# A change to a kernel

A Trainium2 kernel in Tile for eight cores. Each change is traced through the code before it is run; then its result is given, and at the end why.

## The inputs

From the reference program:

~~~python
kernel_name = 'mk_decoder_preln_d1_seqx_r4_4f6002'
~~~

The reference program's inputs, by name, type and shape, before any split over the cores:

~~~text
x: bfloat16 [4, 512, 256]
ctx_1024: bfloat16 [4, 64, 256]
L0_attn_Wq: bfloat16 [256, 256]
L0_attn_bq: bfloat16 [256]
L0_attn_Wk: bfloat16 [256, 256]
L0_attn_bk: bfloat16 [256]
L0_attn_Wv: bfloat16 [256, 256]
L0_attn_bv: bfloat16 [256]
L0_attn_Wo: bfloat16 [256, 256]
L0_attn_bo: bfloat16 [256]
L0_xattn_Wq: bfloat16 [256, 256]
L0_xattn_bq: bfloat16 [256]
L0_xattn_Wk: bfloat16 [256, 256]
L0_xattn_bk: bfloat16 [256]
L0_xattn_Wv: bfloat16 [256, 256]
L0_xattn_bv: bfloat16 [256]
L0_xattn_Wo: bfloat16 [256, 256]
L0_xattn_bo: bfloat16 [256]
L0_ffn_gate_w: bfloat16 [256, 32]
L0_ffn_shared_gate_w: bfloat16 [256, 512]
L0_ffn_shared_up_w: bfloat16 [256, 512]
L0_ffn_shared_down_w: bfloat16 [512, 256]
L0_ffn_routed_gate_w: bfloat16 [32, 256, 512]
L0_ffn_routed_up_w: bfloat16 [32, 256, 512]
L0_ffn_routed_down_w: bfloat16 [32, 512, 256]
~~~

## The kernel

This version passes the check below.

~~~python
import numpy as np
from concourse import bass, mybir
from concourse.kernels.custom_comms.mesh import tile_mesh_allgather_device
bf = mybir.dt.bfloat16
f16 = mybir.dt.float16
f32 = mybir.dt.float32
i32 = mybir.dt.int32
u32 = mybir.dt.uint32
ALU = mybir.AluOpType
ACT = mybir.ActivationFunctionType
AX = mybir.AxisListType
GROUPS = [list(range(8))]
BIG = 20000.0
CAP = 128
def input_shard_spec():
    return {
        "x": (("core_a", "core_b"), None, None),
        "ctx_1024": (("core_a", "core_b"), None, None),
    }
def _tables():
    p = np.arange(128)
    h = np.zeros((128, 348), np.float16)
    e = np.arange(32)
    h[:, 316:348] = 1024 * (e % 4) + 128 * (e // 4)
    h[:, 0:128] = np.eye(128)
    h[:, 128:160] = np.arange(32)
    h[:, 160:168] = np.arange(8)[None, :] * 128 + p[:, None]
    h[112:, 185] = BIG
    h[:, 188:316] = np.arange(1, 129)
    koh = np.zeros((16, 512), np.float16)
    blkind = np.zeros((128, 4, 128), np.float16)
    for kt in range(4):
        row = 8 * (kt // 2) + p // 16
        koh[row, kt * 128 + p] = 1
        blkind[p, kt, row] = 1
    koh[0] = 1
    q = np.arange(256)
    blkq = 8 * (q // 128) + (q % 128) // 16
    pen = (-BIG * (np.arange(16)[:, None] > blkq[None, :])).astype(np.float16)
    g = np.zeros((128, 128 + 512 + 256 + 8), np.float16)
    g[:, 0:128] = p[:, None] < p[None, :]
    g[:, 128:640] = blkind.reshape(128, 512)
    g[:16, 640:896] = pen < 0
    g[:, 896:904] = p[:, None] // 16 == np.arange(8)[None, :]
    core = np.zeros((8, 128, 9), np.float32)
    core[:, :, 0:8] = np.arange(8)[None, :] <= np.arange(8)[:, None, None]
    core[:, :, 8] = 4.0 * np.arange(8)[:, None]
    sel = np.zeros((16, 8, 128), np.float16)
    for i in range(16):
        sel[i, i // 2, 64 * (i % 2):64 * (i % 2) + 64] = 1
    return {"sel": sel, "first": h, "second": g, "koh": koh, "pen": pen, "core": core}
def kernel(tc, ins, outs):
    nc = tc.nc
    V, S, G, PE, SP = nc.vector, nc.scalar, nc.gpsimd, nc.tensor, nc.sync
    out = outs[0]
    T = {k: nc.inline_tensor(v, name="tb_" + k) for k, v in _tables().items()}
    with (
        tc.sbuf_pool(name="cst", bufs=1) as cp,
        tc.sbuf_pool(name="wk", bufs=2) as wk,
        tc.psum_pool(name="ps", bufs=3) as pp,
    ):
        def bank(tag, dt=f32):
            bufs = {"a": 2, "b": 2, "c": 2, "o0": 1, "o1": 1}[tag]
            n = 512 if dt == f32 else 1024
            return pp.tile([128, n], dt, name="bk" + tag, tag=tag, bufs=bufs)
        def load(name, shape, dt, src, eng=None):
            tl = cp.tile(shape, dt, name=name)
            (eng or SP).dma_start(out=tl[:], in_=src)
            return tl
        S.preload_act_table_set("exp_and_others")
        warm = cp.tile([128, 512], f16, name="warm")
        V.memset(warm[:], 0.0)
        wps = bank("b")
        for i in range(9):
            PE.matmul(wps[:], lhsT=warm[:, 0:128], rhs=warm[:], start=True, stop=True)
        X = cp.tile([128, 2, 2, 256], bf, name="X")
        xv = ins["x"][0].rearrange("(t p two) d -> p t two d", t=2, two=2)
        W = {}
        def load_w(a, m, eng):
            W[a, m] = load(f"w_{a}{m}", [128, 2, 256], bf, ins[f"L0_{a}_{m}"].rearrange("(c p) i -> p c i", p=128), eng)
        SP.dma_start(out=X[:, 0], in_=xv[:, 0])
        first = load("first", [128, 348], f16, T["first"][:], S)
        base32 = first[:, 316:348]
        SP.dma_start(out=X[:, 1], in_=xv[:, 1])
        load_w("attn", "Wk", S)
        load_w("attn", "Wq", SP)
        load_w("attn", "Wv", S)
        ident16 = first[:, 0:128]
        iota32 = first[:, 128:160]
        tokid = first[:, 160:168]
        negz = first[:, 184:186]
        iota128 = first[:, 188:316]
        ident32 = cp.tile([128, 128], f32, name="ident32")
        V.tensor_copy(ident32[:], ident16)
        identb = cp.tile([128, 128], bf, name="identb")
        G.tensor_copy(identb[:], ident16)
        bcol = {}
        for a in ("attn", "xattn"):
            for m in ("bk", "bq", "bv"):
                tb = cp.tile([128, 2], bf, name=f"bb_{a}{m}")
                G.dma_start(out=tb[:], in_=ins[f"L0_{a}_{m}"].rearrange("(c p) -> p c", p=128))
                tl = cp.tile([128, 2], f32, name=f"b_{a}{m}")
                G.tensor_scalar_mul(tl[:], tb[:], 0.25 if m == "bq" else 1.0)
                bcol[a, m] = tl
        brow = {}
        for a in ("attn", "xattn"):
            tl = cp.tile([128, 256], bf, name=f"bo_{a}")
            G.dma_start(out=tl[:], in_=ins[f"L0_{a}_bo"][:].partition_broadcast(128))
            brow[a] = tl
        Qp = cp.tile([128, 2, 8, 256], f16, name="Qp")
        Kst = cp.tile([128, 8, 512], f16, name="Kst")
        V.memset(Qp[64:128, 0], 0.0)
        G.memset(Qp[0:64, 1], 0.0)
        for e in range(2):
            SP.dma_start(out=Qp[64 * e:64 * e + 16, e], in_=T["pen"][:].unsqueeze(1).broadcast_to((16, 8, 256)))
            SP.dma_start(out=Kst[64 * e:64 * e + 16], in_=T["koh"][:].unsqueeze(1).broadcast_to((16, 8, 512)))
        sel = cp.tile([128, 8, 128], f16, name="sel")
        G.memset(sel[:], 0.0)
        SP.dma_start(out=sel[0:16], in_=T["sel"][:])
        nmt = cp.tile([128, 2, 128], f16, name="nmt")
        G.memset(nmt[:], 0.0)
        NM = cp.tile([128, 2, 8, 128], f16, name="NM")
        G.memset(NM[:], 0.0)
        negz32 = cp.tile([128, 2], f32, name="negz32")
        G.tensor_copy(negz32[:], negz)
        def stats(src):
            n = len(src)
            st = wk.tile([128, n, 6], f32, name=f"st{n}", bufs=4)
            mv = wk.tile([128, n, 2], f32, name=f"mv{n}", bufs=4)
            for t in range(n):
                V.bn_stats(st[:, t, :], src[t])
                V.bn_aggr(mv[:, t, :], st[:, t, :])
            yield mv
            ve = wk.tile([128, n], f32, name=f"ve{n}", bufs=4)
            V.tensor_scalar(ve[:], mv[:, :, 1], 1e-5, 256.0, ALU.add, ALU.mult)
            y = wk.tile([128, n], f32, name=f"ry{n}", bufs=4)
            V.tensor_scalar(y[:].bitcast(i32), ve[:].bitcast(i32), -0.5, 1597463007.0, ALU.mult, ALU.add)
            a = wk.tile([128, n], f32, name=f"ra{n}", bufs=4)
            for c in (3.0, 12.0):
                if n == 1:
                    V.scalar_tensor_tensor(a[:], y[:], ve[:], y[:], ALU.mult, ALU.mult)
                else:
                    V.tensor_tensor(a[:], y[:], ve[:], ALU.mult)
                    V.tensor_tensor(a[:], a[:], y[:], ALU.mult)
                V.scalar_tensor_tensor(y[:], a[:], -c, y[:], ALU.add, ALU.mult)
            return mv, y
        def layernorm(src, h):
            mv, r = yield from stats(src)
            for t in range(len(src)):
                V.tensor_scalar(h[:, t, :], src[t], mv[:, t, 0:1], r[:, t:t + 1], ALU.subtract, ALU.mult)
            return mv, r
        def weight_t(a, m, scale=1.0):
            wt = cp.tile([128, 2, 256], bf, name=f"wt_{a}{m}")
            ps = bank("b", bf)
            for ic in range(2):
                for oc in range(2):
                    PE.transpose(ps[:, ic * 256 + oc * 128: ic * 256 + oc * 128 + 128], W[a, m][:, oc, ic * 128:(ic + 1) * 128], identb[:])
            S.activation(wt[:].rearrange("p c o -> p (c o)"), ps[:, 0:512], ACT.Copy, scale=scale)
            return wt
        WkT = weight_t("attn", "Wk")
        WqT = weight_t("attn", "Wq", 0.25)
        WvT = weight_t("attn", "Wv")
        hT = [cp.tile([128, 2, 2, 2, 128], f16, name=f"h1T{z}") for z in range(2)]
        for t in range(2):
            h1 = wk.tile([128, 2, 256], f32, name="h1")
            for _ in layernorm([X[:, t, 0], X[:, t, 1]], h1):
                pass
            ps = bank("a")
            for ic in range(2):
                for two in range(2):
                    PE.transpose(ps[:, (2 * ic + two) * 128:(2 * ic + two + 1) * 128], h1[:, two, ic * 128:(ic + 1) * 128], ident32[:])
            p4 = ps[:].rearrange("p (c w q) -> p c (w q)", c=2, w=2)
            S.activation(hT[0][:, :, t].rearrange("p c w q -> p c (w q)"), p4, ACT.Copy)
            V.tensor_tensor(hT[1][:, :, t].rearrange("p c w q -> p c (w q)"), p4, hT[0][:, :, t].rearrange("p c w q -> p c (w q)"), ALU.subtract)
        par = PE.partition_id() % 2
        kd = nc.dram_tensor("kd", [2, 128, 3, 512], f16)
        qd = nc.dram_tensor("qd", [2, 128, 3, 256], f16)
        khl = cp.tile([128, 2, 3, 512], f16, name="khl")
        qhl = cp.tile([128, 2, 3, 256], f16, name="qhl")
        for oc in range(2):
            psk = bank("b")
            for t in range(2):
                n = 0
                for ic in range(2):
                    for hl in range(2):
                        PE.matmul(psk[:, t * 256:(t + 1) * 256], lhsT=WkT[:, ic, oc * 128:(oc + 1) * 128], rhs=hT[hl][:, ic, t].rearrange("p w q -> p (w q)"), start=n == 0, stop=n == 3)
                        n += 1
            psq = bank("a")
            n = 0
            for ic in range(2):
                for hl in range(2):
                    PE.matmul(psq[:, 0:256], lhsT=WqT[:, ic, oc * 128:(oc + 1) * 128], rhs=hT[hl][:, ic, :, bass.ds(par, 1), :].rearrange("p t o q -> p t (o q)"), start=n == 0, stop=n == 3)
                    n += 1
            S.activation(khl[:, oc, 0], psk[:], ACT.Identity, bias=bcol["attn", "bk"][:, oc:oc + 1])
            S.activation(qhl[:, oc, 1], psq[:, 0:256], ACT.Identity, bias=bcol["attn", "bq"][:, oc:oc + 1])
            V.scalar_tensor_tensor(khl[:, oc, 1], psk[:], bcol["attn", "bk"][:, oc:oc + 1], khl[:, oc, 0], ALU.add, ALU.subtract)
            V.tensor_copy(khl[:, oc, 2], khl[:, oc, 0])
            V.scalar_tensor_tensor(qhl[:, oc, 0], psq[:, 0:256], bcol["attn", "bq"][:, oc:oc + 1], qhl[:, oc, 1], ALU.add, ALU.subtract)
            V.tensor_copy(qhl[:, oc, 2], qhl[:, oc, 1])
            SP.dma_start(out=kd[oc], in_=khl[:, oc])
            SP.dma_start(out=qd[oc], in_=qhl[:, oc])
        for oc in range(2):
            for e in range(2):
                SP.dma_start(out=Kst[64 * e + 16:64 * e + 64, 4 * oc:4 * oc + 4], in_=kd[oc].rearrange("(i e d) r f -> e (d r) i f", e=2, d=16)[e])
            for e in range(2):
                SP.dma_start(out=Qp[64 * e + 16:64 * e + 64, e, 4 * oc:4 * oc + 4], in_=qd[oc].rearrange("(i e d) r f -> e (d r) i f", e=2, d=16)[e])
        pid = SP.partition_id()
        Xo = cp.tile([128, 2, 1, 256], bf, name="Xo")
        SP.dma_start(out=Xo[:], in_=xv[:, :, bass.ds(pid % 2, 1), :])
        second = load("second", [128, 904], f16, T["second"][:])
        tri16 = second[:, 0:128]
        blkind = second[:, 128:640].rearrange("p (k b) -> p k b", k=4)
        cmask = second[:, 640:896]
        hmask = second[:, 896:904]
        load_w("attn", "Wo", SP)
        load_w("xattn", "Wk", SP)
        load_w("xattn", "Wv", SP)
        ctxs = load("ctxs", [64, 256], bf, ins["ctx_1024"][0])
        load_w("xattn", "Wq", SP)
        load_w("xattn", "Wo", SP)
        gatew = load("gatew", [128, 2, 32], bf, ins["L0_ffn_gate_w"].rearrange("(c p) e -> p c e", p=128))
        core = load("core", [128, 9], f32, T["core"][bass.ds(pid, 1)].rearrange("o p t -> (o p) t"))
        rle = core[:, 0:8]
        c4 = core[:, 8:9]
        sg = load("sg", [128, 2, 512], bf, ins["L0_ffn_shared_gate_w"].rearrange("(c p) e -> p c e", p=128))
        su = load("su", [128, 2, 512], bf, ins["L0_ffn_shared_up_w"].rearrange("(c p) e -> p c e", p=128))
        sd = load("sd", [128, 4, 256], bf, ins["L0_ffn_shared_down_w"].rearrange("(c p) e -> p c e", p=128))
        rg = load("rg", [128, 4, 2, 512], bf, ins["L0_ffn_routed_gate_w"][bass.ds(pid * 4, 4)].rearrange("e (c p) i -> p e c i", p=128))
        ru = load("ru", [128, 4, 2, 512], bf, ins["L0_ffn_routed_up_w"][bass.ds(pid * 4, 4)].rearrange("e (c p) i -> p e c i", p=128))
        rd = load("rd", [128, 4, 4, 256], bf, ins["L0_ffn_routed_down_w"][bass.ds(pid * 4, 4)].rearrange("e (c p) i -> p e c i", p=128))
        Va = cp.tile([128, 4, 16, 17], f16, name="Va")
        G.memset(Va[:, :, :, 16:17], 1.0)
        for t in range(2):
            psv = bank("a")
            for two in range(2):
                n = 0
                for ic in range(2):
                    for hl in range(2):
                        PE.matmul(psv[:, two * 256:(two + 1) * 256], lhsT=hT[hl][:, ic, t, two, :], rhs=WvT[:, ic, :], start=n == 0, stop=n == 3)
                        n += 1
            V.tensor_copy(Va[:, 2 * t:2 * t + 2, :, 0:16], psv[:].rearrange("p (t h d) -> p t h d", t=2, h=16))
        psb = bank("a")
        for kt in range(4):
            PE.matmul(psb[:, 0:272], lhsT=blkind[:, kt, :], rhs=Va[:, kt].rearrange("p h d -> p (h d)"), start=kt == 0, stop=kt == 3)
        Vb = cp.tile([128, 272], f16, name="Vb")
        S.activation(Vb[:], psb[:, 0:272], ACT.Copy)
        SV = cp.tile([128, 2, 272], f32, name="SV")
        for t in range(2):
            pss = bank("a")
            PE.matmul(pss[:, 0:272], lhsT=cmask[:, t * 128:(t + 1) * 128], rhs=Vb[:], start=True, stop=True)
            S.activation(SV[:, t, :], pss[:, 0:272], ACT.Copy)
        def out_const(a, wt):
            bvb = cp.tile([128, 2, 128], bf, name="bvb" + a)
            for ic in range(2):
                G.tensor_scalar(bvb[:, ic, :], ones16[:], bcol[a, "bv"][:, ic:ic + 1], None, ALU.mult)
            ps = bank("c")
            for ic in range(2):
                PE.matmul(ps[:, 0:256], lhsT=bvb[:, ic, :], rhs=wt[:, ic, :], start=ic == 0, stop=ic == 1)
            r = cp.tile([128, 256], f32, name="oc" + a)
            V.tensor_tensor(r[:], ps[:, 0:256], brow[a][:], ALU.add)
            return r
        ones16 = cp.tile([128, 128], f16, name="ones16")
        G.memset(ones16[:], 1.0)
        WoT = weight_t("attn", "Wo")
        XkT = weight_t("xattn", "Wk")
        XvT = weight_t("xattn", "Wv")
        XqT = weight_t("xattn", "Wq", 0.25)
        XoT = weight_t("xattn", "Wo")
        oc1 = out_const("attn", WoT)
        oc2 = out_const("xattn", XoT)
        xb = cp.tile([128, 2, 256], f32, name="xb")
        for t in range(2):
            G.tensor_tensor(xb[:, t], Xo[:, t, 0], oc1[:], ALU.add)
        cT = cp.tile([128, 2, 2, 64], bf, name="cT")
        psc = bank("b", bf)
        for ic in range(2):
            PE.transpose(psc[:, ic * 64:ic * 64 + 64], ctxs[:, ic * 128:(ic + 1) * 128], identb[0:64, 0:64])
        for r in range(2):
            V.tensor_copy(cT[:, :, r, :], psc[:, 0:128].rearrange("p (c k) -> p c k", c=2))
        psk = bank("b")
        for oc in range(2):
            for ic in range(2):
                PE.matmul(psk[:, oc * 64:oc * 64 + 64], lhsT=XkT[:, ic, oc * 128:(oc + 1) * 128], rhs=cT[:, ic, 0, :], start=ic == 0, stop=ic == 1)
        k2s = cp.tile([128, 2, 2, 64], f16, name="k2s")
        K2 = cp.tile([128, 2, 2, 8, 64], f16, name="K2")
        for oc in range(2):
            S.activation(k2s[:, 0, oc], psk[:, oc * 64:oc * 64 + 64], ACT.Identity, bias=bcol["xattn", "bk"][:, oc:oc + 1])
            V.scalar_tensor_tensor(k2s[:, 1, oc], psk[:, oc * 64:oc * 64 + 64], bcol["xattn", "bk"][:, oc:oc + 1], k2s[:, 0, oc], ALU.add, ALU.subtract)
            for hl in range(2):
                G.tensor_tensor(K2[:, hl, oc], k2s[:, hl, oc].unsqueeze(1).broadcast_to((128, 8, 64)), hmask.unsqueeze(2).broadcast_to((128, 8, 64)), ALU.mult)
        V2 = cp.tile([128, 8, 2, 17], f16, name="V2")
        G.memset(V2[:], 0.0)
        G.memset(V2[0:64, :, 0, 16:17], 1.0)
        G.memset(V2[64:128, :, 1, 16:17], 1.0)
        psv = bank("b")
        for ic in range(2):
            PE.matmul(psv[:, 0:256], lhsT=cT[:, ic].rearrange("p r k -> p (r k)"), rhs=XvT[:, ic, :], start=ic == 0, stop=ic == 1)
        pv4 = psv[:, 0:256].rearrange("p (j e d) -> p j e d", j=8, e=2)
        for e in range(2):
            V.tensor_copy(V2[64 * e:64 * e + 64, :, e, 0:16], pv4[64 * e:64 * e + 64, :, e, :])
        x1 = cp.tile([128, 2, 256], f32, name="x1")
        x1b = cp.tile([128, 2, 256], f32, name="x1b")
        x2 = cp.tile([128, 2, 256], f32, name="x2")
        x3 = cp.tile([128, 2, 256], f32, name="x3")
        h3 = cp.tile([128, 2, 256], f32, name="h3")
        h3T = cp.tile([128, 2, 2, 128], f16, name="h3T")
        eix = cp.tile([128, 2, 8], u32, name="eix")
        meta = cp.tile([128, 2, 8], u32, name="meta")
        yall = cp.tile([128, 2, 8, 256], bf, name="yall")
        agx = [nc.dram_tensor(f"agx{t}", [1024, 256], bf) for t in range(2)]
        ret = [nc.dram_tensor(f"ret{t}", [4, 8, 128, 256], bf) for t in range(2)]
        xs = [cp.tile([128, 256], bf, name=f"xs{t}") for t in range(2)]
        gsum = cp.tile([128, 32], f32, name="gsum")
        psg = bank("c")
        for ic in range(2):
            PE.matmul(psg[:, 0:32], lhsT=ones16[:], rhs=gatew[:, ic, :], start=ic == 0, stop=ic == 1)
        V.tensor_scalar(gsum[:], psg[:, 0:32], -1.0, None, ALU.mult)
        O = [bank("o0"), bank("o1")]
        def max_units():
            late = None
            for t in range(2):
                q = slice(128 * t, 128 * t + 128)
                for g in range(4):
                    mx = wk.tile([128, 2, 2], f32, name="mx", bufs=3)
                    for u in range(2 + 2 * t):
                        if t == 0:
                            j = 2 * g + u
                            s0 = bank("a")
                            for e in range(2):
                                PE.matmul(s0[:, e * 256:(e + 1) * 256], lhsT=Qp[:, e, j, q], rhs=Kst[:, j, 0:256], start=True, stop=True)
                            V.reduce_max(mx[:, u, :], s0[:].rearrange("p (e k) -> p e k", e=2), axis=AX.X)
                        else:
                            j, e = 2 * g + u // 2, u % 2
                            s1 = bank("a")
                            PE.matmul(s1[:], lhsT=Qp[:, e, j, q], rhs=Kst[:, j, :], start=True, stop=True)
                            V.reduce_max(mx[:, u // 2, e:e + 1], s1[:], axis=AX.X)
                        if late:
                            late()
                            late = None
                        yield
                    V.tensor_scalar(NM[:, t, 2 * g:2 * g + 2, 0:128:64], mx[:], -1.0, negz32[:, t:t + 1], ALU.mult, ALU.min)
                    def late(t=t, g=g, q=q):
                        ps = bank("c" if t == 0 else "b", f16)
                        for i in range(2):
                            PE.transpose(ps[:, i * 128:(i + 1) * 128], NM[:, t, 2 * g + i, :], ident16)
                        for e in range(2):
                            S.activation(Qp[64 * e:64 * e + 1, e, 2 * g:2 * g + 2, q], ps[64 * e:64 * e + 1, 0:256].rearrange("p (j q) -> p j q", j=2), ACT.Copy)
            late()
            yield
        def attention_units():
            pv = None
            for t in range(2):
                q = slice(128 * t, 128 * t + 128)
                for j in range(8):
                    for e in ((None,), (0, 1))[t]:
                        b = bank("b")
                        if t == 0:
                            b4 = b[:].rearrange("p (k e q) -> p k e q", k=2, e=2)
                            for n in range(4):
                                PE.matmul(b4[:, n % 2, n // 2], lhsT=Kst[:, j, (n % 2) * 128:(n % 2) * 128 + 128], rhs=Qp[:, n // 2, j, q], start=n == 0, stop=n == 3)
                        else:
                            for kt in range(4):
                                PE.matmul(b[:, kt * 128:(kt + 1) * 128], lhsT=Kst[:, j, kt * 128:(kt + 1) * 128], rhs=Qp[:, e, j, q], start=kt == 0, stop=kt == 3)
                        pT = wk.tile([128, 512], f16, name="pT", bufs=3)
                        S.activation(pT[:], b[:], ACT.Exp)
                        if pv:
                            pv()
                        def pv(t=t, j=j, e=e, pT=pT):
                            for ee in (0, 1) if t == 0 else (e,):
                                h = 2 * j + ee
                                nk = 2 + 2 * t
                                for kt in range(nk):
                                    c = kt * 256 + ee * 128 if t == 0 else kt * 128
                                    PE.matmul(O[t][:, h * 17:h * 17 + 17], lhsT=pT[:, c:c + 128], rhs=Va[:, kt, h, :], start=kt == 0, stop=kt == nk - 1)
                        yield
            pv()
            yield
        ex = [None, None]
        def masked_part(t):
            E = cp.tile([128, 16], f32, name=f"E{t}")
            S.activation(E[:].rearrange("p (j e) -> p j e", e=2), NM[:, t, :, 0:128:64], ACT.Exp)
            ex[t] = cp.tile([128, 16, 17], f32, name=f"ex{t}")
            G.tensor_tensor(ex[t][:], SV[:, t].rearrange("p (h d) -> p h d", h=16), E[:].unsqueeze(2).broadcast_to((128, 16, 17)), ALU.mult)
        def split(t, src, tag, box):
            hi = wk.tile([128, 2, 128], f16, name=f"hi{t}")
            lo = wk.tile([128, 2, 128], f16, name=f"lo{t}")
            ps = bank(tag)
            for ic in range(2):
                PE.transpose(ps[:, ic * 128:(ic + 1) * 128], src[:, ic * 128:(ic + 1) * 128], ident32[:])
            p3 = ps[:, 0:256].rearrange("p (c q) -> p c q", c=2)
            yield
            S.activation(hi[:], p3, ACT.Copy)
            yield
            V.tensor_tensor(lo[:], p3, hi[:], ALU.subtract)
            box[:] = [hi, lo]
        def times(ps, z, wt):
            n = 0
            for x in z:
                for ic in range(2):
                    PE.matmul(ps, lhsT=x[:, ic], rhs=wt[:, ic, :], start=n == 0, stop=n == 3)
                    n += 1
        def chain(t):
            A, Bk = ("c", "c") if t == 0 else ("a", "b")
            z = []
            tot = wk.tile([128, 16, 17], f32, name=f"tot{t}")
            V.tensor_tensor(tot[:], O[t][:, 0:272].rearrange("p (h d) -> p h d", h=16), ex[t][:], ALU.add)
            rc = wk.tile([128, 16], f32, name=f"rc{t}")
            V.reciprocal(rc[:], tot[:, :, 16])
            cx = wk.tile([128, 256], f32, name=f"cx{t}")
            V.tensor_tensor(cx[:].rearrange("p (h d) -> p h d", h=16), tot[:, :, 0:16], rc[:].unsqueeze(2).broadcast_to((128, 16, 16)), ALU.mult)
            yield
            yield from split(t, cx, A, z)
            yield
            ps = bank(Bk)
            times(ps[:, 0:256], z, WoT)
            yield
            V.tensor_tensor(x1[:, t], ps[:, 0:256], xb[:, t], ALU.add)
            h2 = wk.tile([128, 1, 256], f32, name=f"h2{t}")
            yield from layernorm([x1[:, t]], h2)
            yield
            yield from split(t, h2[:, 0], A, z)
            G.tensor_tensor(x1b[:, t], x1[:, t], oc2[:], ALU.add)
            yield
            q2 = wk.tile([128, 2, 2, 128], f16, name=f"q2{t}")
            psq = bank(Bk)
            for oc in range(2):
                n = 0
                for x in z:
                    for ic in range(2):
                        PE.matmul(psq[:, oc * 128:(oc + 1) * 128], lhsT=XqT[:, ic, oc * 128:(oc + 1) * 128], rhs=x[:, ic], start=n == 0, stop=n == 3)
                        n += 1
            yield
            bq = bcol["xattn", "bq"]
            for oc in range(2):
                S.activation(q2[:, 0, oc], psq[:, oc * 128:(oc + 1) * 128], ACT.Identity, bias=bq[:, oc:oc + 1])
            yield
            mx = wk.tile([128, 16], f32, name=f"mx2{t}")
            ss = []
            for oc in range(2):
                ss.append(bank(A))
                PE.matmul(ss[oc][:], lhsT=q2[:, 0, oc], rhs=K2[:, 0, oc].rearrange("p h k -> p (h k)"), start=True, stop=True)
                V.scalar_tensor_tensor(q2[:, 1, oc], psq[:, oc * 128:(oc + 1) * 128], bq[:, oc:oc + 1], q2[:, 0, oc], ALU.add, ALU.subtract)
            yield
            V.reduce_max(mx[:, 0:8], ss[0][:].rearrange("p (h k) -> p h k", h=8), axis=AX.X)
            yield
            V.reduce_max(mx[:, 8:16], ss[1][:].rearrange("p (h k) -> p h k", h=8), axis=AX.X)
            def scores(oc, b):
                for j in range(4):
                    n = j
                    for a, c in ((0, 0), (0, 1), (1, 0)):
                        PE.matmul(b[:, j * 128:(j + 1) * 128], lhsT=K2[:, a, oc, 2 * j:2 * j + 2, :].rearrange("p h k -> p (h k)"), rhs=q2[:, c, oc], start=n == 0, stop=False)
                        n += 1
            def shift(oc, b):
                for j in range(4):
                    PE.matmul(b[:, j * 128:(j + 1) * 128], lhsT=sel[:, oc * 4 + j, :], rhs=nmt[:, t], start=False, stop=j == 3)
                p2 = wk.tile([128, 512], f16, name=f"p2{t}")
                S.activation(p2[:], b[:], ACT.Exp)
                return p2
            def pv2(oc, p2):
                for j in range(4):
                    jj = oc * 4 + j
                    PE.matmul(O2[:, jj * 34:jj * 34 + 34], lhsT=p2[:, j * 128:(j + 1) * 128], rhs=V2[:, jj].rearrange("p e d -> p (e d)"), start=True, stop=True)
            b0 = bank(Bk)
            scores(0, b0)
            nm2 = wk.tile([128, 16], f16, name=f"nm2{t}")
            V.tensor_scalar(nm2[:], mx[:], -1.0, None, ALU.mult)
            yield
            pn = bank(A, f16)
            PE.transpose(pn[0:16, 0:128], nm2[:], ident16)
            V.tensor_copy(nmt[0:16, t, :], pn[0:16, 0:128])
            yield
            O2 = bank(f"o{t}")
            b1 = bank(A)
            scores(1, b1)
            p20 = shift(0, b0)
            yield
            p21 = shift(1, b1)
            yield
            pv2(0, p20)
            yield
            pv2(1, p21)
            yield
            tot2 = O2[:, 0:272].rearrange("p (h d) -> p h d", h=16)
            V.reciprocal(rc[:], tot2[:, :, 16])
            V.tensor_tensor(cx[:].rearrange("p (h d) -> p h d", h=16), tot2[:, :, 0:16], rc[:].unsqueeze(2).broadcast_to((128, 16, 16)), ALU.mult)
            yield
            yield from split(t, cx, A, z)
            yield
            ps = bank(Bk)
            times(ps[:, 0:256], z, XoT)
            yield
            V.tensor_tensor(x2[:, t], ps[:, 0:256], x1b[:, t], ALU.add)
            yield ROUTER
            yield from split(t, x2[:, t], A, z)
            st = stats([x2[:, t]])
            mv = next(st)
            yield
            psl = bank(Bk)
            times(psl[:, 0:32], z, gatew)
            lc = wk.tile([128, 32], f32, name=f"lc{t}")
            V.scalar_tensor_tensor(lc[:], gsum[:], mv[:, 0, 0:1], psl[:, 0:32], ALU.mult, ALU.add)
            top = wk.tile([128, 8], f32, name=f"top{t}")
            V.max(top[:], lc[:])
            V.max_index(eix[:, t], top[:], lc[:])
            tile_mesh_allgather_device(tc, meta[:, t], eix[:, t, 0:1], "R p t -> S p (R t)", replica_groups=GROUPS, stream=f"m{t}")
            yield
            try:
                while True:
                    next(st)
            except StopIteration as end:
                r = end.value[1]
            sc = wk.tile([128, 1], f32, name=f"sc{t}")
            V.tensor_scalar(sc[:], top[:, 0:1], r[:], 0.5, ALU.mult, ALU.mult)
            S.activation(sc[:], sc[:], ACT.Tanh)
            V.tensor_scalar(h3[:, t], x2[:, t], mv[:, 0, 0:1], r[:], ALU.subtract, ALU.mult)
            V.tensor_scalar(sc[:], sc[:], 0.5, 0.5, ALU.mult, ALU.add)
            V.tensor_scalar(xs[t][:], h3[:, t], sc[:], None, ALU.mult)
            tile_mesh_allgather_device(tc, agx[t][:].rearrange("(r p) d -> p r d", p=128), xs[t][:], "R p d -> S p R d", replica_groups=GROUPS, stream=f"x{t}")
            yield
        def swiglu(t, xT, wg, wu, wd, box):
            pg, pu = bank("b"), bank("c")
            for ps, w in ((pg, wg), (pu, wu)):
                for I in range(4):
                    for ic in range(2):
                        PE.matmul(ps[:, I * 128:(I + 1) * 128], lhsT=w[:, ic, I * 128:(I + 1) * 128], rhs=xT[:, ic], start=ic == 0, stop=ic == 1)
                if ps is pg:
                    th = wk.tile([128, 512], f32, name="th", bufs=3)
                    S.activation(th[:], pg[:], ACT.Tanh, scale=0.5)
            yield
            V.scalar_tensor_tensor(th[:], th[:], 1.0, pg[:], ALU.add, ALU.mult)
            act = wk.tile([128, 512], bf, name="act", bufs=3)
            V.tensor_tensor(act[:], th[:], pu[:], ALU.mult)
            yield
            ps = bank("o1")
            for I in range(4):
                PE.matmul(ps[:, 0:256], lhsT=act[:, I * 128:(I + 1) * 128], rhs=wd[:, I, :], start=I == 0, stop=I == 3)
            box[:] = [ps]
        def shared(t):
            ps = bank("o0")
            for ic in range(2):
                PE.transpose(ps[:, ic * 128:(ic + 1) * 128], h3[:, t, ic * 128:(ic + 1) * 128], ident32[:])
            S.activation(h3T[:, t], ps[:, 0:256].rearrange("p (c q) -> p c q", c=2), ACT.Copy)
            yield
            box = []
            yield from swiglu(t, h3T[:, t], sg, su, sd, box)
            V.scalar_tensor_tensor(x3[:, t], box[0][:, 0:256], 0.5, x2[:, t], ALU.mult, ALU.add)
            yield
        lst = [cp.tile([128, 4], i32, name=f"lst{t}") for t in range(2)]
        ri = [cp.tile([128, 1], i32, name=f"ri{t}") for t in range(2)]
        def lists(t):
            eloc = wk.tile([128, 8], f32, name="eloc")
            V.tensor_scalar(eloc[:], meta[:, t], c4, None, ALU.subtract)
            oh = wk.tile([128, 4, 8], f16, name="oh")
            V.tensor_tensor(oh[:], eloc[:].unsqueeze(1).broadcast_to((128, 4, 8)), iota32[:, 0:4].unsqueeze(2).broadcast_to((128, 4, 8)), ALU.is_equal)
            yield
            cnt = wk.tile([128, 4], f16, name="cnt")
            with nc.allow_low_precision("counts up to 8"):
                V.reduce_sum(cnt[:], oh[:], axis=AX.X)
            pb = bank(("o0", "a")[t])
            PE.matmul(pb[:, 0:4], lhsT=tri16, rhs=cnt[:], start=True, stop=True)
            inc = wk.tile([128, 4, 8], f32, name="inc")
            for e in range(4):
                V.tensor_tensor_scan(inc[:, e], ones16[:, 0:8], oh[:, e], 0.0, ALU.mult, ALU.add)
            A = wk.tile([128, 8, 4], f16, name="A")
            V.tensor_tensor(A[:], oh[:].rearrange("p e c -> p c e"), tokid.unsqueeze(2).broadcast_to((128, 8, 4)), ALU.mult)
            yield
            V.tensor_tensor(inc[:], inc[:], pb[:, 0:4].unsqueeze(2).broadcast_to((128, 4, 8)), ALU.add)
            V.tensor_tensor(inc[:], inc[:], oh[:], ALU.mult)
            pos = wk.tile([128, 8], f32, name="pos")
            V.reduce_sum(pos[:], inc[:].rearrange("p e c -> p c e"), axis=AX.X)
            yield
            B = wk.tile([128, 8, 128], f16, name="B")
            pl = bank(("o0", "a")[t])
            for c in range(8):
                V.tensor_scalar(B[:, c, :], iota128, pos[:, c:c + 1], None, ALU.is_equal)
                PE.matmul(pl[:, 0:4], lhsT=B[:, c, :], rhs=A[:, c, :], start=c == 0, stop=c == 7)
                if c % 2 == 1:
                    yield
            V.tensor_copy(lst[t][:], pl[:, 0:4])
            yield
        def gathers(t):
            xg = []
            for e in range(4):
                g = wk.tile([128, 256], bf, name="xg", bufs=8)
                G.indirect_dma_start(out=g[:], out_offset=None, in_=agx[t][:], in_offset=bass.IndirectOffsetOnAxis(ap=lst[t][:, e:e + 1].bitcast(u32), axis=0))
                xg.append(g)
            return xg
        def expert(t, e, xg):
            px = bank("o0", bf)
            for ic in range(2):
                PE.transpose(px[:, ic * 128:(ic + 1) * 128], xg[:, ic * 128:(ic + 1) * 128], identb[:])
            xT = wk.tile([128, 2, 128], bf, name="xT", bufs=3)
            S.activation(xT[:].rearrange("p c q -> p (c q)"), px[:, 0:256], ACT.Copy)
            yield
            box = []
            yield from swiglu(t, xT, rg[:, e], ru[:, e], rd[:, e], box)
            ye = wk.tile([128, 256], bf, name="ye", bufs=4)
            S.activation(ye[:], box[0][:, 0:256], ACT.Copy, scale=0.5)
            tile_mesh_allgather_device(tc, ret[t][e].rearrange("r p d -> p r d"), ye[:], "R p d -> S p R d", replica_groups=GROUPS, stream=f"r{t}{e}")
            yield
        def pipeline(gens):
            gens, live = list(gens), []
            while gens or live:
                if gens:
                    live.insert(0, gens.pop(0))
                live = [g for g in live if next(g, g) is not g]
                yield
        big = cp.tile([128, 2], f32, name="big")
        ok = cp.tile([128, 2], f32, name="ok")
        late = cp.tile([128, 2, 32], f32, name="late")
        def rows(t):
            own = wk.tile([128, 1], f32, name="own")
            V.tensor_copy(own[:], eix[:, t, 0:1])
            m = wk.tile([128, 8], f32, name="mb")
            V.tensor_copy(m[:], meta[:, t])
            oh = wk.tile([128, 32, 8], f16, name="oh32")
            V.tensor_tensor(oh[:], m[:].unsqueeze(1).broadcast_to((128, 32, 8)), iota32.unsqueeze(2).broadcast_to((128, 32, 8)), ALU.is_equal)
            yield
            cnt = wk.tile([128, 32], f16, name="cnt32")
            with nc.allow_low_precision("counts up to 8"):
                V.reduce_sum(cnt[:], oh[:], axis=AX.X)
            pb = bank("a")
            PE.matmul(pb[:, 0:32], lhsT=tri16, rhs=cnt[:], start=True, stop=False)
            PE.matmul(pb[:, 32:64], lhsT=ones16[:], rhs=cnt[:], start=False, stop=True)
            base = wk.tile([128, 32], f32, name="base")
            V.scalar_tensor_tensor(base[:], iota32, own[:], base32, ALU.is_equal, ALU.mult)
            row = wk.tile([128, 1], f32, name="row")
            V.reduce_sum(row[:], base[:], axis=AX.X)
            sel32 = wk.tile([128, 40], f32, name="sel32")
            V.scalar_tensor_tensor(sel32[:, 32:40], m[:], own[:], rle, ALU.is_equal, ALU.mult)
            yield
            V.scalar_tensor_tensor(sel32[:, 0:32], iota32, own[:], pb[:, 0:32], ALU.is_equal, ALU.mult)
            V.reduce_max(big[:, t:t + 1], pb[:, 32:64], axis=AX.X)
            pos = wk.tile([128, 1], f32, name="pos1")
            V.reduce_sum(pos[:], sel32[:], axis=AX.X)
            V.tensor_scalar(ok[:, t:t + 1], pos[:], CAP + 0.5, None, ALU.is_lt)
            V.tensor_scalar(pos[:], pos[:], float(CAP), -1.0, ALU.min, ALU.add)
            V.tensor_tensor(ri[t][:], pos[:], row[:], ALU.add)
            nh = wk.tile([128, 1], f32, name="nh")
            V.tensor_scalar(nh[:], ok[:, t:t + 1], -0.5, 0.5, ALU.mult, ALU.add)
            V.tensor_scalar(late[:, t], iota32, own[:], nh[:], ALU.is_equal, ALU.mult)
            yield
        flag = cp.tile([128, 1], i32, name="flag")
        def overflow():
            V.tensor_tensor(flag[:], big[:, 0:1], big[:, 1:2], ALU.max)
            most = nc.values_load(flag[0:1, 0:1], min_val=0, max_val=1024)
            with tc.If(most > CAP):
                xsT = []
                for t in range(2):
                    px = bank("o0", bf)
                    for ic in range(2):
                        PE.transpose(px[:, ic * 128:(ic + 1) * 128], xs[t][:, ic * 128:(ic + 1) * 128], identb[:])
                    xsT.append(wk.tile([128, 2, 128], bf, name="xT", bufs=3))
                    S.activation(xsT[t][:].rearrange("p c q -> p (c q)"), px[:, 0:256], ACT.Copy)
                with tc.For_i(0, 32, 1) as i:
                    w = []
                    for m, c in (("gate", 2), ("up", 2), ("down", 4)):
                        w.append(wk.tile([128, c, 1024 // c], bf, name="ow" + m, bufs=1))
                        SP.dma_start(out=w[-1][:], in_=ins[f"L0_ffn_routed_{m}_w"][bass.ds(i, 1)].rearrange("o (c p) f -> p (o c) f", p=128))
                    for t in range(2):
                        box = []
                        run(swiglu(t, xsT[t], *w, box))
                        V.scalar_tensor_tensor(x3[:, t], box[0][:, 0:256], late[:, t, bass.ds(i, 1)], x3[:, t], ALU.mult, ALU.add)
        def collect(t):
            yg = wk.tile([128, 256], bf, name="yg")
            G.indirect_dma_start(out=yg[:], out_offset=None, in_=ret[t][:].rearrange("e r p d -> (e r p) d"), in_offset=bass.IndirectOffsetOnAxis(ap=ri[t][:].bitcast(u32), axis=0))
            yield
            yo = wk.tile([128, 256], bf, name="yo")
            V.scalar_tensor_tensor(yo[:], yg[:], ok[:, t:t + 1], x3[:, t], ALU.mult, ALU.add)
            tile_mesh_allgather_device(tc, yall[:, t], yo[:], "R p d -> S p R d", replica_groups=GROUPS, stream=f"y{t}")
            for hf in range(2):
                ov = out[2 * hf:2 * hf + 2].rearrange("b (t p two) d -> t p b two d", t=2, two=2)[t]
                (SP, (SP, S)[t])[hf].dma_start(out=ov, in_=yall[:, t, 4 * hf:4 * hf + 4].rearrange("p (b two) d -> p b two d", two=2))
            yield
        def run(gen, n=10 ** 6):
            for _ in range(n):
                if next(gen, gen) is gen:
                    return False
            return True
        def weave(a, b):
            while run(a, 1):
                run(b, 1)
        ROUTER = "router"
        shared_early = 5
        EN = mybir.EngineType
        mu, au, ch0, ch1 = max_units(), attention_units(), chain(0), chain(1)
        run(mu, 5)
        for i in range(8):
            run(au, 1)
            run(mu, 1)
            if i == 4:
                masked_part(0)
        run(au, 1)
        run(ch0)
        run(mu, 1)
        for i in range(15):
            run(au, 1)
            run(mu, 1)
        masked_part(1)
        run(mu)
        run(au)
        run(ch1, 7)
        with tc.manual_schedule(engines={EN.PE, EN.DVE, EN.Activation, EN.Pool}):
            xg = [[], []]
            def batch0():
                yield from lists(0)
                xg[0] = gathers(0)
                yield
            def expert_at(t, e):
                yield from expert(t, e, xg[t][e])
            p = pipeline([shared(0)] + [expert_at(0, e) for e in range(4)] + [shared(1)] + [expert_at(1, e) for e in range(4)])
            b0 = batch0()
            run(ch1, 2)
            while next(ch1) is not ROUTER:
                if not run(b0, 1) and shared_early:
                    run(p, 1)
                    shared_early -= 1
            run(ch1)
            run(p, 0)
            run(lists(1))
            xg[1] = gathers(1)
            run(p, 2)
            run(rows(0))
            run(p, 4)
            run(rows(1))
            run(p)
            overflow()
            run(collect(0))
            run(collect(1))
~~~

## The check

Each version is built for the chip and then run in the instruction-level simulator with its race detector on. The run must end, and the outputs must be finite and agree with the reference within bounds. A version can fail by a data race, a semaphore race, a deadlock, NaN or inf, wrong values, a read of memory that it has not written, or a refusal by the build. The simulator fills memory that was never written with NaN and refuses most reads of bytes that still belong to an earlier tile. Tile gives a tile its slot at its first write; tiles of one tag take their slots in the order in which the code first writes them, while other ready work may be reordered; a deadlock over slots is found when the kernel is built.

## Change 1, to the kernel above

~~~diff
--- before.py
+++ after.py
@@ -316,6 +316,7 @@
             PE.matmul(psg[:, 0:32], lhsT=ones16[:], rhs=gatew[:, ic, :], start=ic == 0, stop=ic == 1)
         V.tensor_scalar(gsum[:], psg[:, 0:32], -1.0, None, ALU.mult)
         O = [bank("o0"), bank("o1")]
+        SUB, ROUND, ROUTER = "sub", "round", "router"
         def max_units():
             late = None
             for t in range(2):
@@ -526,8 +527,10 @@
                 if ps is pg:
                     th = wk.tile([128, 512], f32, name="th", bufs=3)
                     S.activation(th[:], pg[:], ACT.Tanh, scale=0.5)
+                    yield SUB
             yield
             V.scalar_tensor_tensor(th[:], th[:], 1.0, pg[:], ALU.add, ALU.mult)
+            yield SUB
             act = wk.tile([128, 512], bf, name="act", bufs=3)
             V.tensor_tensor(act[:], th[:], pu[:], ALU.mult)
             yield
@@ -603,8 +606,16 @@
             while gens or live:
                 if gens:
                     live.insert(0, gens.pop(0))
-                live = [g for g in live if next(g, g) is not g]
-                yield
+                for g in list(live) if banks_free else live[::-1]:
+                    while (got := next(g, g)) is SUB:
+                        yield SUB
+                    if got is g:
+                        live.remove(g)
+                    yield SUB
+                yield ROUND
+        def rounds(p, n):
+            while n and (got := next(p, p)) is not p:
+                n -= got is ROUND
         big = cp.tile([128, 2], f32, name="big")
         ok = cp.tile([128, 2], f32, name="ok")
         late = cp.tile([128, 2, 32], f32, name="late")
@@ -680,8 +691,6 @@
         def weave(a, b):
             while run(a, 1):
                 run(b, 1)
-        ROUTER = "router"
-        shared_early = 5
         EN = mybir.EngineType
         mu, au, ch0, ch1 = max_units(), attention_units(), chain(0), chain(1)
         run(mu, 5)
@@ -691,39 +700,44 @@
             if i == 4:
                 masked_part(0)
         run(au, 1)
-        run(ch0)
         run(mu, 1)
         for i in range(15):
             run(au, 1)
             run(mu, 1)
+            run(ch0, 99)
         masked_part(1)
         run(mu)
         run(au)
         run(ch1, 7)
         with tc.manual_schedule(engines={EN.PE, EN.DVE, EN.Activation, EN.Pool}):
             xg = [[], []]
-            def batch0():
+            def expert_at(t, e):
+                yield from expert(t, e, xg[t][e])
+            p = pipeline([shared(0)] + [expert_at(0, e) for e in range(4)] + [shared(1)] + [expert_at(1, e) for e in range(4)])
+            def first():
+                yield from ch0
                 yield from lists(0)
                 xg[0] = gathers(0)
                 yield
-            def expert_at(t, e):
-                yield from expert(t, e, xg[t][e])
-            p = pipeline([shared(0)] + [expert_at(0, e) for e in range(4)] + [shared(1)] + [expert_at(1, e) for e in range(4)])
-            b0 = batch0()
-            run(ch1, 2)
+            banks_free = False
+            bg = first()
             while next(ch1) is not ROUTER:
-                if not run(b0, 1) and shared_early:
+                if not run(bg, 1):
                     run(p, 1)
-                    shared_early -= 1
+            run(bg)
             run(ch1)
-            run(p, 0)
+            banks_free = True
+            rounds(p, 0)
             run(lists(1))
             xg[1] = gathers(1)
-            run(p, 2)
+            rounds(p, 3)
             run(rows(0))
-            run(p, 4)
+            rounds(p, 4)
             run(rows(1))
             run(p)
             overflow()
-            run(collect(0))
-            run(collect(1))
+            c0, c1 = collect(0), collect(1)
+            run(c0, 1)
+            run(c1, 1)
+            run(c0)
+            run(c1)
~~~

### Trace

1. Hunks in order.
 - `SUB, ROUND, ROUTER` are bound before the generators; the later `ROUTER` and `shared_early` go.
 - `swiglu` gains two `yield SUB`: after the `th` activation (tags b, th) and after the DVE op on `th`.
 - `pipeline` is stepped in pieces, with a direction chosen by `banks_free`; `rounds` counts `ROUND`.
 - `run(ch0)` moves into the 15-trip loop as `run(ch0, 99)` (tags c, o0).
 - The manual region: `batch0` becomes `first()`, `run(ch1, 2)` goes, early `p` steps are pieces (tags b, c, o0, th, act, xT), and round counts change to 3 and 4.
 - `collect(0)` and `collect(1)` are interleaved (tags yg, yo).

2. Names. `def first()` rebinds the name of the tile `first`. Does anything read the tile later? `ident16`, `iota32`, `tokid`, `negz`, `iota128` and `base32` were sliced at the top, and no closure names `first`. `banks_free` is first read when `p` is first advanced, after `banks_free = False`. The ternary in the `for` header parses and both branches are copies, so `live.remove(g)` is safe. This closes.

3. Does `ch0` start before O[0] is complete? The eight trips run t=0 units j=0..7; each unit emits the previous `pv`. The following `run(au, 1)` emits j=7's. Trip 0 of the 15 adds one more t=1 unit, then `run(ch0, 99)`. The chain has about 30 yields, so it ends in trip 0; ROUTER does not stop `run`. `masked_part(0)` ran at i=4, after ten `mu` units, and the NM writes for t=0 end by the ninth. All inputs are written first. Trips 1..14 find an exhausted generator, as does `yield from ch0`.

4. Does the moved chain meet other users of its banks? Chain 0 uses c and o0. The t=1 `mu` units use a, and their `late` uses b since `"c" if t == 0 else "b"`; the t=0 `late` calls are all emitted by `mu` unit 9, and 15 have run. Attention uses b. Within the chain, `psq`, `ss[0]` and `ss[1]` want three c tiles from two slots: the second `psq` subtraction is coded after the matmul into `ss[1]`, but it needs only `q2[:, 0, 1]` and `psq`. This is still outside `manual_schedule`, so that ready DVE op can go first. Had this chain reached the manual region it would stall there; 99 exceeds its yields, so it does not.

5. The piece counts. `run(ch1, 7)` stops after layernorm. The loop's `next(ch1)` values are yields 8 to 25, with ROUTER the 26th, hence 18 bodies. `bg` gives 8 yields from `lists(0)` (oh, cnt, pos, four from B, lst) and one after `gathers(0)`: bodies 1..9. Bodies 10..18 are nine pieces of `p`, body k following ch1 yield 7+k.
 - Piece 1: shared(0) transpose in o0 and h3T. Piece 2: ROUND.
 - Piece 3: pg of s0 in b, th. Piece 4: pu in c. Piece 5: px of e0 in o0. Piece 6: ROUND.
 - Pieces 7 and 8: th product, act of s0. Piece 9: pg of e0 in b.
 `xg[0]` is filled before piece 5, and `h3[:, 0]` came from chain 0.

6. Can tag b, two slots, lock up with PE and DVE in code order? First writes run psq (yield 11), b0 (15), pg s0 (body 12, after yield 19), the XoT product (25), pg e0 (body 18), psl.
 - pg s0: psq had its last read at yield 13 and b0 its Exp at 17, so a slot is free.
 - XoT product: pg s0's last read is piece 7 (body 16), and b0's slot is free already.
 - pg e0: the XoT product is unread until the next `next(ch1)`, but the slot of pg s0 is free.
 - psl: the x2 add that precedes it frees the XoT slot while pg e0 stays live.
 Each release precedes the write in code order.

7. Tags a, c, o0, o1 in the early span. In a, `pn` follows both reductions and `b1` follows them too. In c, only pu s0 has been written. In o0, `pl` comes after `pb` is read, the shared transpose after `lst`, px after the h3T copy. In o1, chain 1's O2 is live from yield 17 to 21; the first `bank("o1")` in `swiglu` is in round 4, not reached in nine pieces. The reversed order thus keeps clear of O2.

8. After `banks_free = True`, the list of round 3 is already captured (s0, e0, e1); it resumes at e0's pu, then e1's px, then ROUND, n=2. Round 4, newest first: e2 px; e1 pg in the slot freed by psl while pg e0 is live; e1 pu in pu s0's slot, read at piece 8; then e0 product and act, then s0's o1 matmul and x3. Round 5: e3 px, e2 pg in pg e0's slot, e1 act, e0 o1 after x3 read s0's. With th, act and xT at three buffers, th s0, e0, e1 fit, and xT of e3 takes e0's, whose matmuls ended in round 3. No cycle.

9. Are later batches ready? `rounds(p, 3)` ends after round 5. shared(1) enters at round 6, after `run(ch1)` wrote `h3[:, 1]`. Expert (1,0) enters at round 7, after `xg[1] = gathers(1)`. `rows(0)` comes after round 5 and `rows(1)` after round 9; both use bank a, which `p` never uses. `run(p)` drains the rest, and `overflow` still drives `swiglu` through `run`, which ignores SUB.

10. Exchange order. Earlier code sent r00 before m1; now m1 and x1 go before r00. Is that uniform? The Python trace does not depend on core, so all eight agree. The helper's inner semaphores are not printed, and each stream keeps its own name.

11. `collect`: both `yg` gathers are issued before either result is consumed. Tag yg has two buffers and `yo` two. `ri`, `ok` and x3 for both t are written by then. The second gather waits only for r1 exchanges already issued. Waiting is longer, not circular. The Trainium skill says a DMA reading an earlier DMA's output needs its completion wait; Tile tracks `ret[t]` and places it.

12. Weighing: no read precedes its write, and no in-order slot cycle appears. The riskiest new access is pg of e0 in b at body 18 beside chain 1's XoT product; it closes on `V.scalar_tensor_tensor(th[:], th[:], 1.0, pg[:], ...)` of s0 at piece 7, which frees the other slot. The arithmetic is unchanged. The forecast is a pass, with the unseen exchange helper as the residue of doubt.

Verdict before the run: it passes the check (chance of passing: 87 in 100).

### Result

The version passed the check.

## Why change 1 passed

A near version deadlocked:

~~~text
concourse.bass_interp.DeadlockException: Deadlock detected!
Tile bkb_1305 (needed by I-1306, InstMatmult from kernel.py::401) is waiting for a slot of tag 'b' of pool 'ps' (bufs=2); all of that tag's slots are held by bkb_1259, bkb_1293.
If the tiles on a line above must be live at the same time, raise bufs= for their tag or give some of them another tag.
Core 0, ins I-1307, InstMatmult from kernel.py::401 deadlocked waiting for instruction I-1306, InstMatmult from kernel.py::401 to start in instruction I-1307
Core 0, ins I-1308, InstMatmult from kernel.py::401 deadlocked waiting for instruction I-1307, InstMatmult from kernel.py::401 to start in instruction I-1308
[cut]
~~~

From that version to this one:

~~~diff
--- before.py
+++ after.py
@@ -607,5 +607,5 @@
                 if gens:
                     live.insert(0, gens.pop(0))
-                for g in list(live):
+                for g in list(live) if banks_free else live[::-1]:
                     while (got := next(g, g)) is SUB:
                         yield SUB
@@ -720,4 +720,5 @@
                 xg[0] = gathers(0)
                 yield
+            banks_free = False
             bg = first()
             while next(ch1) is not ROUTER:
@@ -726,4 +727,5 @@
             run(bg)
             run(ch1)
+            banks_free = True
             rounds(p, 0)
             run(lists(1))
~~~

The tightest place is tag b, two slots, during the loop up to `ROUTER`. With `banks_free = False` the pipeline walks `live[::-1]`, oldest first. Piece 7 is therefore s0's `V.scalar_tensor_tensor(th[:], th[:], 1.0, pg[:], ALU.add, ALU.mult)`, the last read of its `pg`. It runs in body 16, two bodies before e0's `pg` (piece 9, body 18), so chain 1's XoT product, before yield 25, finds a slot.

The near version walks `list(live)`, newest first. There s0's `pg` is piece 4 (body 13) and e0's is piece 8 (body 17), while s0's read would be piece 10. The loop has only nine pieces. Before body 18 chain 1 asks for `bank(Bk)`, a third b tile. The read that would free s0's slot comes later in the code, behind chain 1's x2 add on DVE, which needs that very product.

The message fits: bkb_1305 waits, with bkb_1259 and bkb_1293 holding both slots. The waiting instruction is at `kernel.py::401`; counted from the hunk headers, that line is the one `PE.matmul` in `times`, and the XoT product is the first call of `times` in the manual region. With one number for each tile and each instruction of the printed code, s0's `pg`, e0's `pg` and the XoT tile lie 34 and 12 apart, as 1259, 1293 and 1305 do. The deciding rule, two slots with manual order, comes from `bufs`, `manual_schedule` and the message.

On a chip. No chip run of this version is shown, and a pass in the simulator leaves that open.

The trace in hindsight. The forecast was right. Step 6 decided it: s0's `pg` is read at piece 7, before e0's at piece 9. Step 4's "it would stall there" is false as reasoned: the second `psq` subtraction is a DVE operation that needs no `ss[1]`, so order within each engine does not block it; no run shows that placement. Step 7's O2 "live from yield 17" is off: its first write is `pv2`, before yield 19. Its counts for tags c and o1 hold. The other counts hold on recounting: 18 bodies, nine for `bg`, nine pieces. The simulator pass settles the doubt about the exchange helper for this check; step 10 had rested on its unprinted code.

To carry over. When a software pipeline is stepped between another chain's steps under a manual order, list each tag's first writes and last reads piece by piece; the walk direction alone can put a slot's release behind the request that needs it.
